# A change to a kernel

A Trainium2 kernel in Tile. Each change is traced through the code before it is run; then its result is given, and at the end why.

## The inputs

From the reference program:

~~~python
kernel_name = 'mk_prb_d2_jaxref_r4_e6f30c'
~~~

The reference program's inputs, by name, type and shape:

~~~text
L0_attn_x: float32 [8, 512, 256]
L0_attn_Wq: float32 [256, 1024]
L0_attn_bq: float32 [1024]
L0_attn_Wk: float32 [256, 1024]
L0_attn_bk: float32 [1024]
L0_attn_Wv: float32 [256, 1024]
L0_attn_bv: float32 [1024]
L0_attn_Wo: float32 [1024, 256]
L0_attn_bo: float32 [256]
L0_ffn_weight_int8: int8 [256, 256]
L0_ffn_weight_scale: float32 [256, 1]
L0_ffn_bias: float32 [256]
L1_attn_compare_left: float32 [256, 64]
L1_attn_compare_right: float32 [256, 64]
L1_attn_threshold: float32 [1]
L1_attn_gate_bias: float32 [1]
L1_ffn_W_r: float32 [256, 256]
L1_ffn_W_k: float32 [256, 256]
L1_ffn_W_v: float32 [256, 256]
L1_ffn_mu_r: float32 [256]
L1_ffn_mu_k: float32 [256]
~~~

## The kernel

This version passes the check below.

~~~python
from contextlib import ExitStack
import concourse.bass as bass
import concourse.tile as tile
from concourse import mybir
from concourse.masks import make_causal_mask, make_identity
from concourse._compat import with_exitstack
F32 = mybir.dt.float32
BF16 = mybir.dt.bfloat16
I8 = mybir.dt.int8
AF = mybir.ActivationFunctionType
ALU = mybir.AluOpType
AX = mybir.AxisListType
PSUM = bass.MemoryType.PSUM
P = 128
B, S, D = 8, 512, 256
H, L = 16, 64
NT = S // P
NK = D // P
NG = H // 4
NP = H // 2
KC = 64
WARM = 13
LN_EPS = 1e-5
Q_EPS = 1e-5
MASKED = -8e9
BIG = 3.0e38
Q = 32
NH = NP // 4
UNITS = ((15,), (14, 0), (13, 1), (12, 2), (11, 3), (10, 4), (9, 5), (8, 6), (7,))
RUNS = (UNITS[0:2], UNITS[2:4], UNITS[4:6], UNITS[6:8], UNITS[8:9])
PLACE = {i: n for n, i in enumerate(i for us in UNITS for i in us)}
BIAS = 2 * S
TURNS = BIAS + 3 * NP
ROUND = 12582912.0
@with_exitstack
def two_layers(
    ctx: ExitStack, tc, x, turns, Wq, Wk, Wv, Wo, w8, rows, sides, second, gates, out,
):
    nc = tc.nc
    const = ctx.enter_context(tc.tile_pool(name="const", bufs=1))
    big = ctx.enter_context(tc.tile_pool(name="big", bufs=2))
    small = ctx.enter_context(tc.tile_pool(name="small", bufs=8))
    xpool = ctx.enter_context(tc.tile_pool(name="xpool", bufs=1))
    far = ctx.enter_context(tc.tile_pool(name="far", bufs=1, space=bass.MemoryType.DRAM))
    ps = ctx.enter_context(tc.tile_pool(name="ps", bufs=8, space=PSUM))
    def bank(name):
        return ps.tile([P, S], F32, tag="b", name=name)
    def whole(name, columns=S):
        t = big.tile([P, NK * (S + 1)], F32, tag="big", name=name)
        return t[:, : NK * columns].rearrange("p (k n) -> p k n", k=NK)
    def tokens(b):
        return x[b].rearrange("(t p) c -> p t c", p=P)
    def output_tile(name):
        return xpool.tile([P, NT, D], F32, tag="x1", name=name, bufs=3)
    x1_far = [far.tile([P, NT * D], F32, name=f"x1f_{b}") for b in range(B)]
    xn_far = [far.tile([P, NK * S], F32, name=f"xnf_{b}") for b in range(B)]
    def load_x(b, parts=1):
        t = xpool.tile([P, NT, D], F32, tag="x", name=f"x_{b}")
        for h in range(parts):
            rows = slice(h * NT // parts, (h + 1) * NT // parts)
            nc.sync.dma_start(t[:, rows, :], tokens(b)[:, rows, :])
        return t
    cs = const.tile([P, TURNS], F32, name="cs")
    wqkv = [const.tile([P, NG, NK, 4 * L], F32, name=f"w{n}") for n in "qkv"]
    def load_group(which, g, n=1):
        nc.sync.dma_start(wqkv[which][:, g : g + n], (Wq, Wk, Wv)[which][:, g : g + n])
    x_next = [load_x(0, 2)]
    load_group(0, 0)
    load_group(1, 0)
    nc.sync.dma_start(cs, turns)
    load_group(0, 1)
    load_group(1, 1)
    load_group(2, 0, 2)
    load_group(0, 2, 2)
    load_group(1, 2, 2)
    load_group(2, 2, 2)
    ident = const.tile([P, P], F32, name="ident")
    make_identity(nc, ident)
    warm = bank("warm")
    for _ in range(WARM):
        nc.tensor.matmul(warm[:, :P], ident, ident, start=True, stop=True)
    cmask = const.tile([P, S], F32, name="cmask")
    nc.gpsimd.memset(cmask, 0.0)
    for j in range(4):
        own = cmask[j * Q : j * Q + Q, S - Q :]
        nc.gpsimd.affine_select(
            out=own, in_=own, compare_op=ALU.is_ge, fill=MASKED, base=0,
            pattern=[[-1, Q]], channel_multiplier=1,
        )
    mhalf = const.tile([P, NT], F32, name="mhalf")
    nc.gpsimd.memset(mhalf, -0.5)
    crl = const.tile([P, NK, 2 * KC], F32, name="crl")
    w2 = wqkv[1].rearrange("p g k n -> p (g k n)")[:, : 3 * NK * D].rearrange(
        "p (j k n) -> p j k n", j=3, k=NK
    )
    gs = const.tile([P, 2 * NK + 2], F32, name="gs")
    nmus = const.tile([P, 2 * NK], F32, name="nmus")
    tg = gs[:, 2 * NK :]
    w8b = const.tile([P, NK, D], BF16, name="w8b")
    rw = const.tile([P, 3, D], F32, name="rw")
    bob = rw[:, 1, :]
    xs = const.tile([P, 2], F32, name="xs")
    def load_second():
        nc.scalar.dma_start(crl, sides.rearrange("(k p) n -> p k n", p=P))
        nc.scalar.dma_start(gs, gates)
    def spread_second():
        nc.vector.tensor_scalar(crl[:, :, :KC], crl[:, :, :KC], 1.0 / D**0.5, None, ALU.mult)
        nc.vector.tensor_scalar(nmus, gs[:, : 2 * NK], -1.0, 1.0, ALU.mult, ALU.add)
    def statistics(src, name, parts=1):
        st = small.tile([P, NT, 6], F32, tag="st", name=f"st_{name}", bufs=2)
        mv = small.tile([P, NT, 2], F32, tag="mv", name=f"mv_{name}", bufs=2)
        ve = small.tile([P, NT], F32, tag="ve", name=f"ve_{name}", bufs=2)
        rstd = small.tile([P, NT], F32, tag="rstd", name=f"rstd_{name}", bufs=2)
        for h in range(parts):
            rows = slice(h * NT // parts, (h + 1) * NT // parts)
            for t in range(NT)[rows]:
                nc.vector.bn_stats(st[:, t, :], src[:, t, :])
            for t in range(NT)[rows]:
                nc.vector.bn_aggr(mv[:, t, :], st[:, t, :])
            nc.vector.tensor_scalar(ve[:, rows], mv[:, rows, 1], LN_EPS, None, ALU.add)
            nc.gpsimd.tensor_tensor(rstd[:, rows], ve[:, rows], mhalf[:, rows], ALU.pow)
        return mv, rstd
    def normalise(src, dst, stats):
        mv, rstd = stats
        for t in range(NT):
            nc.vector.tensor_scalar(
                dst[:, t, :], src[:, t, :], mv[:, t, 0:1], rstd[:, t : t + 1],
                ALU.subtract, ALU.mult,
            )
    x1s = {}
    def fetch_output(b, dst):
        x1s[b] = dst
        nc.sync.dma_start(dst.rearrange("p t n -> p (t n)"), x1_far[b])
    def fetch_input(b, r):
        nc.sync.dma_start(r.rearrange("p a n -> p (a n)"), xn_far[b])
        return r
    def quantise(b, r, xq):
        r = r.rearrange("p a n -> p (a n)")
        xq_ = xq.rearrange("p k n -> p (k n)")
        nc.vector.tensor_scalar(r, r, xs[:, 1:2], ROUND, ALU.mult, ALU.add)
        nc.vector.tensor_scalar(xq_, r, -ROUND, -128.0, ALU.add, ALU.max)
        nc.vector.tensor_scalar(xq_, xq_, 127.0, None, ALU.min)
    def add_quantised(b, half, xq, u):
        rows = slice(2 * half, 2 * half + 2)
        acc = bank(f"acc_{b}_{half}").rearrange("p (j n) -> p j n", j=2)
        for j in range(2):
            tok = bass.ts(2 * half + j, P)
            for k in range(NK):
                nc.tensor.matmul(
                    acc[:, j, :], xq[:, k, tok], w8b[:, k, :], start=(k == 0), stop=(k == NK - 1)
                )
        u = u.rearrange("p (j n) -> p j n", j=2)
        for j in range(2):
            nc.vector.scalar_tensor_tensor(
                u[:, j, :], acc[:, j, :], xs[:, 0:1], rw[:, 0, :], ALU.mult, ALU.mult
            )
        nc.gpsimd.tensor_tensor(x1s[b][:, rows, :], x1s[b][:, rows, :], u, ALU.add)
    xns, xts, mixed, lr, pcs, sums = {}, {}, {}, {}, {}, {}
    def norm(b, dst):
        xns[b] = dst
        stats = statistics(x1s[b], f"b{b}")
        return lambda: normalise(x1s[b], dst, stats)
    def turn_input(b, dst):
        nc.vector.memset(dst[:, :, 0:1], 0.0)
        for k in range(NK):
            pb = bank(f"pyt_{b}_{k}")
            for t in range(NT):
                nc.tensor.transpose(
                    pb[:, bass.ts(t, P)], xns[b][:, t, bass.ts(k, P)], ident
                )
            nc.scalar.copy(dst[:, k, 1:], pb)
        xts[b] = dst
    def sides_of(b, one, two):
        pb = bank(f"plr_{b}")
        for k in range(NK):
            nc.tensor.matmul(
                pb, crl[:, k, :], xts[b][:, k, 1:], start=(k == 0), stop=(k == NK - 1)
            )
        nc.scalar.copy(one, pb)
        nc.sync.dma_start(two[:KC, :], one[KC:, :])
        nc.sync.dma_start(two[KC:, :], one[:KC, :])
        lr[b] = one, two
    first_sides = wqkv[0].rearrange("p g k n -> p (g k n)")[:, : 2 * S].rearrange(
        "p (t s) -> p t s", t=2
    )
    with ExitStack() as c0:
        c0.enter_context(tc.manual_schedule())
        def pool(name, bufs, **kw):
            return c0.enter_context(tc.tile_pool(name=name, bufs=bufs, **kw))
        work = pool("work", 1)
        qk = pool("qk", 4)
        prob = pool("prob", 4)
        attp = pool("att", 4)
        away = pool("away", 2, space=bass.MemoryType.DRAM)
        def line(name):
            return work.tile([P, S], F32, tag="w", name=name, bufs=2)
        wo = work.tile([P, NP, D], F32, name="wo")
        rest = {}
        def load_rest():
            rest[0] = work.tile([P, NK, D // 4], mybir.dt.int32, tag="xq", name="w8i")
            for dst, src in (
                (wo, Wo.rearrange("(c p) n -> p c n", p=P)),
                (rest[0], w8.rearrange("(k p) n -> p k n", p=P)),
                (rw, rows.to_broadcast([P, 3 * D]).rearrange("p (r n) -> p r n", r=3)),
            ):
                nc.scalar.dma_start(dst, src)
        def spread_rest():
            nc.vector.tensor_copy(w8b, rest.pop(0).bitcast(I8))
            nc.gpsimd.tensor_tensor(bob, bob, rw[:, 2, :], ALU.add)
        xnT = {}
        amax = work.tile([P, B], F32, name="amax")
        normed, seen = {}, {}
        def look_at(b):
            xt = x_next.pop(0)
            seen[b] = xt, statistics(xt, f"a{b}", parts=2 if b == 0 else 1)
        def prepare(b):
            xt, stats = seen.pop(b)
            normalise(xt, xt, stats)
            normed[b] = xt
        def transpose_x(b):
            xn = normed.pop(b)
            xnT[b] = whole(f"xnT_{b}")
            for k in range(NK):
                pb = bank(f"pxt_{b}_{k}")
                for t in range(NT):
                    nc.tensor.transpose(
                        pb[:, bass.ts(t, P)], xn[:, t, bass.ts(k, P)], ident
                    )
                nc.scalar.copy(xnT[b][:, k, :], pb)
            nc.sync.dma_start(xn_far[b], xnT[b].rearrange("p k n -> p (k n)"))
            nc.vector.tensor_reduce(
                amax[:, b : b + 1], xn, AX.XY, ALU.max, apply_absolute_value=True
            )
        spread = {}
        def greatest():
            m = small.tile([P, 1], F32, tag="m", name="m", bufs=1)
            nc.vector.tensor_reduce(m, amax, AX.X, ALU.max)
            spread[0] = line("mm")[:, :P]
            nc.vector.tensor_copy(spread[0], m.to_broadcast([P, P]))
        def scale_of_x():
            pb = bank("pmax")
            nc.tensor.transpose(pb[:, :P], spread.pop(0), ident)
            g = small.tile([P, 1], F32, tag="g", name="g", bufs=1)
            nc.vector.tensor_reduce(g, pb[:, :P], AX.X, ALU.max)
            nc.vector.tensor_scalar(xs[:, 0:1], g, 1.0 / 127.0, Q_EPS, ALU.mult, ALU.max)
            nc.vector.reciprocal(xs[:, 1:2], xs[:, 0:1])
        atts = {}
        def fetch(b):
            x1s[b] = output_tile(f"x1_{b}")
            nc.sync.dma_start(x1s[b], tokens(b))
        def add_biases(b):
            for t in range(NT):
                nc.gpsimd.tensor_tensor(x1s[b][:, t, :], x1s[b][:, t, :], bob, ALU.add)
        def finish(at):
            b, g = divmod(at, NH)
            for half in range(2):
                rows = slice(2 * half, 2 * half + 2)
                pw = bank(f"pw_{at}_{half}").rearrange("p (j n) -> p j n", j=2)
                for j in range(2):
                    tok = bass.ts(2 * half + j, P)
                    for p in range(4):
                        nc.tensor.matmul(
                            pw[:, j, :], atts[at, p][:, tok], wo[:, 4 * g + p, :],
                            start=(p == 0), stop=(p == 3),
                        )
                nc.vector.tensor_tensor(x1s[b][:, rows, :], pw, x1s[b][:, rows, :], ALU.add)
            if g == NH - 1:
                nc.sync.dma_start(x1_far[b], x1s[b].rearrange("p t n -> p (t n)"))
        heads_of, vs = {}, {}
        evicted, stores = {}, {}
        def project_qk(at, which):
            b, g = divmod(at, NG)
            w = wqkv[which]
            l, y = (
                work.tile([P, 2, S], F32, tag=tag, name=f"{tag}_{at}_{which}", bufs=2) for tag in "ly"
            )
            for t in range(2):
                pb = bank(f"pq_{at}_{which}_{t}")
                for k in range(NK):
                    nc.tensor.matmul(
                        pb, w[:, g, k, bass.ts(t, P)], xnT[b][:, k, :],
                        start=(k == 0), stop=(k == NK - 1),
                    )
                bias = BIAS + which * NP + 2 * g + t
                nc.scalar.activation(l[:, t, :], pb, AF.Identity, bias=cs[:, bias : bias + 1])
            for n in range(4):
                nc.sync.dma_start(y[bass.ts(n ^ 1, Q)], l[bass.ts(n, Q)])
            evicted[at, which] = l, y
        def turn_qk(at, which):
            l, y = evicted.pop((at, which))
            h = qk.tile([P, 2, S], F32, tag=f"h{which}", name=f"h_{at}_{which}")
            for dst, src, table in ((h, l, cs[:, :S]), (y, y, cs[:, S : 2 * S])):
                nc.vector.tensor_tensor(
                    dst, src, table[:, None, :].to_broadcast([P, 2, S]), ALU.mult
                )
            nc.gpsimd.tensor_tensor(h, h, y, ALU.add)
            heads_of[at, which] = h
        def project_v(at):
            b, g = divmod(at, NH)
            stores[at] = away.tile([4, P, NT * P], F32, tag="v", name=f"va_{at}")
            for half in range(2):
                v = work.tile([P, 4, 2, P], F32, tag="v", name=f"v_{at}_{half}", bufs=2)
                for j in range(2):
                    pb = bank(f"pv_{at}_{half}_{j}")
                    for k in range(NK):
                        nc.tensor.matmul(
                            pb.rearrange("p (g n) -> p g n", g=2),
                            xnT[b][:, k, bass.ts(2 * half + j, P)],
                            wqkv[2][:, 2 * g : 2 * g + 2, k, :],
                            start=(k == 0), stop=(k == NK - 1),
                        )
                    nc.scalar.copy(v[:, :, j, :], pb.rearrange("p (r n) -> p r n", r=4))
                nc.sync.dma_start(
                    stores[at][:, :, half * 2 * P : half * 2 * P + 2 * P].rearrange("r p n -> p r n"),
                    v.rearrange("p r t n -> p r (t n)"),
                )
        def load_v(at):
            there = stores.pop(at)
            vs[at] = work.tile([P, 4, NT, P], F32, tag="vr", name=f"vr_{at}")
            for j in range(4):
                nc.sync.dma_start(
                    vs[at][j * Q : j * Q + Q].rearrange("p c t n -> p c (t n)"),
                    there[j].rearrange("(c k) n -> k c n", c=4),
                )
        scored, chances, turned, sums_of, weighed = {}, {}, {}, {}, {}
        def scores(at, run):
            for us in RUNS[run]:
                banks = [bank(f"sc_{at}_{us[0]}_{e}") for e in range(2)]
                col = 0
                for i in us:
                    n = Q * (i + 1)
                    scored[at, i] = [b[:, col : col + n] for b in banks]
                    for j in range(4):
                        q, k = (heads_of[2 * at + j // 2, which] for which in range(2))
                        for e in range(2):
                            rows = slice(e * L, e * L + L)
                            nc.tensor.matmul(
                                scored[at, i][e][j * Q : j * Q + Q, :],
                                q[rows, j % 2, bass.ts(i, Q)], k[rows, j % 2, :n],
                                start=True, stop=True,
                            )
                    col += n
        def soften(at, run):
            if at not in sums_of:
                sums_of[at] = [
                    small.tile([P, 2 * len(PLACE)], F32, tag=f"{n}16", name=f"{n}_{at}", bufs=2)
                    for n in ("nm", "sm", "rs")
                ]
            nm, sm, _ = sums_of[at]
            for us in RUNS[run]:
                p = prob.tile([P, 2, S], F32, tag="p", name=f"p_{at}_{us[0]}")
                col = 0
                for i in us:
                    n = Q * (i + 1)
                    chances[at, i] = p[:, :, col : col + n]
                    for e, sc in enumerate(scored.pop((at, i))):
                        c = 2 * PLACE[i] + e
                        nc.vector.tensor_tensor_reduce(
                            p[:, e, col : col + n], sc, cmask[:, S - n :], -1.0 / L**0.5, BIG,
                            ALU.add, ALU.min, nm[:, c : c + 1],
                        )
                        nc.scalar.activation(
                            p[:, e, col : col + n], p[:, e, col : col + n], AF.Exp,
                            bias=nm[:, c : c + 1], scale=-1.0, accum_out=sm[:, c : c + 1],
                        )
                    col += n
        def divide(at, run):
            _, sm, rs = sums_of[at]
            for us in RUNS[run]:
                first = 2 * PLACE[us[0]]
                which = slice(first, first + 2 * len(us))
                nc.vector.reciprocal(rs[:, which], sm[:, which])
                for i in us:
                    for e in range(2):
                        c = 2 * PLACE[i] + e
                        p = chances[at, i][:, e, :]
                        nc.gpsimd.tensor_scalar(p, p, rs[:, c : c + 1], 1.0, ALU.mult, ALU.mult)
        def pitch(c):
            return NT * 4 - 4 * c - 1
        def turn(at, run):
            if at not in turned:
                turned[at] = [
                    prob.tile([P, 2, 4 * pitch(c) + 1, Q], F32, tag=f"t{c}", name=f"t_{at}_{c}", bufs=1)
                    for c in range(NT)
                ]
            for i in (i for us in RUNS[run] for i in us):
                p = chances.pop((at, i))
                for c in range(i // 4 + 1):
                    n = min(4, i + 1 - 4 * c)
                    at_ = i - 4 * c
                    nc.vector.transpose(
                        turned[at][c][:, :, at_ : at_ + (n - 1) * pitch(c) + 1 : pitch(c), :],
                        p[:, :, c * P : c * P + n * Q].rearrange("p e (c n) -> p e c n", n=Q),
                    )
        def weigh(at):
            t = turned.pop(at)
            banks = [bank(f"av_{at}_{j}") for j in range(4)]
            for i in range(S // Q):
                c, m = divmod(i, 4)
                for j in range(4):
                    rows = slice(j * Q, j * Q + Q)
                    for e in range(2):
                        nc.tensor.matmul(
                            banks[j][e * L : e * L + L, i * Q :],
                            vs[at][rows, m, c, bass.ts(e, L)],
                            t[c][rows, e, m * pitch(c) + m : m * pitch(c) + NT * 4 - 4 * c, :],
                            start=(i == 0), stop=(i == S // Q - 1),
                        )
            weighed[at] = banks
        def keep_weighed(at):
            g = at % NH
            for j, av in enumerate(weighed.pop(at)):
                atts[at, j] = attp.tile([P, S], F32, tag="att", name=f"att_{at}_{j}")
                bv = BIAS + 2 * NP + 4 * g + j
                nc.scalar.activation(atts[at, j], av, AF.Identity, bias=cs[:, bv : bv + 1])
        last = B * NH - 1
        def project(at, which):
            for half in range(2):
                project_qk(2 * at + half, which)
        look_at(0)
        prepare(0)
        transpose_x(0)
        x_next.append(load_x(1))
        project_qk(0, 0)
        project_qk(0, 1)
        turn_qk(0, 0)
        project_qk(1, 0)
        turn_qk(0, 1)
        project_qk(1, 1)
        turn_qk(1, 0)
        project_v(0)
        turn_qk(1, 1)
        load_v(0)
        project_qk(2, 0)
        look_at(1)
        prepare(1)
        project_qk(2, 1)
        for at in range(last + 2):
            b, g = divmod(at, NH)
            run = at <= last
            ahead = at + 1 <= last
            late = last - 1 <= at <= last
            if g == 0 and run:
                fetch(b)
            if late:
                fetch_output(at - last + 1, output_tile(f"x1e_{at}"))
            if last - 2 <= at < last:
                xnl = fetch_input(
                    at - last + 2, xpool.tile([P, NT, D], F32, tag="x", name=f"xnl_{at}")
                )
            if run:
                scores(at, 0)
            if at >= 1:
                turn(at - 1, 4)
            if run:
                soften(at, 0)
            if at == 0:
                turn_qk(2, 0)
                load_rest()
                load_second()
            else:
                weigh(at - 1)
                keep_weighed(at - 1)
            if ahead:
                turn_qk(2 * at + 2, 1)
            if 0 < at <= last:
                load_v(at)
            if run:
                divide(at, 0)
            if at == 0:
                project_qk(3, 1)
                project_qk(3, 0)
            elif ahead:
                turn_qk(2 * at + 3, 1)
            if run:
                scores(at, 1)
                soften(at, 1)
            if at == 0:
                turn_qk(3, 1)
                turn_qk(3, 0)
            if run:
                turn(at, 0)
            if g == 1 and b + 2 < B:
                look_at(b + 2)
            if run:
                divide(at, 1)
            if 0 < at < last:
                project(at + 1, 0)
            if run:
                scores(at, 2)
                soften(at, 2)
            if 0 < at < last:
                turn_qk(2 * at + 2, 0)
            if run:
                turn(at, 1)
                divide(at, 2)
            if g == 1 and b + 2 < B:
                prepare(b + 2)
            if late:
                finish(at - 1)
            elif ahead:
                project_v(at + 1)
            if run:
                scores(at, 3)
                soften(at, 3)
            if 0 < at < last:
                turn_qk(2 * at + 3, 0)
            if run:
                turn(at, 2)
                divide(at, 3)
            if g == 0 and b + 1 < B:
                transpose_x(b + 1)
                if b + 2 < B:
                    x_next.append(load_x(b + 2))
            if at >= 1 and not late:
                finish(at - 1)
            if at == last:
                for half in range(2):
                    add_quantised(1, half, xq, line(f"u_1_{half}"))
                first_norm()
                turn_input(0, whole("yt_0", S + 1))
            if run:
                scores(at, 4)
                soften(at, 4)
                turn(at, 3)
            if at + 2 <= last:
                project(at + 2, 1)
            elif ahead:
                project_v(at + 1)
            if run:
                divide(at, 4)
            if at == 0:
                spread_rest()
                spread_second()
            if g == 0 and run:
                add_biases(b)
            if at == last - 3:
                greatest()
            elif at == last - 2:
                scale_of_x()
                xq = work.tile([P, NK, S], BF16, tag="xq", name="xq_0")
                quantise(0, xnl, xq)
            elif at == last - 1:
                for half in range(2):
                    add_quantised(0, half, xq, line(f"u_0_{half}"))
                xq = work.tile([P, NK, S], BF16, tag="xq", name="xq_1")
                quantise(1, xnl, xq)
                nc.sync.dma_start(w2, second.rearrange("j (k p) n -> p j k n", p=P))
                first_norm = norm(0, whole("yn_0").rearrange("p k (t n) -> p (k t) n", n=D))
            elif at == last:
                second_norm = norm(1, xpool.tile([P, NT, D], F32, tag="x", name="yn_1"))
                sides_of(0, first_sides[:, 0, :], first_sides[:, 1, :])
                second_norm()
    with ExitStack() as c1:
        c1.enter_context(tc.manual_schedule(engines={mybir.EngineType.PE}))
        def pool(name, bufs, **kw):
            return c1.enter_context(tc.tile_pool(name=name, bufs=bufs, **kw))
        act = pool("act", 2)
        def fetch_late(b):
            fetch_output(b, act.tile([P, NT, D], F32, tag="x1", name=f"x1l_{b}", bufs=4))
            xq = act.tile([P, NK, S], BF16, tag="xq", name=f"xq_{b}")
            quantise(b, fetch_input(b, act.tile([P, NK, S], F32, tag="xnl", name=f"xnl_{b}")), xq)
            return xq
        def complete(b, xq):
            for half in range(2):
                add_quantised(b, half, xq, act.tile([P, S], F32, tag="u", name=f"u_{b}_{half}"))
        def mix(b):
            xt, mixed[b] = xts[b], []
            for s in (1, 0):
                mx = act.tile([P, NK, S], F32, tag=f"mix{s}", name=f"mix_{b}_{s}")
                for k in range(NK):
                    nc.scalar.activation(
                        mx[:, k, :], xt[:, k, :S], AF.Copy, scale=nmus[:, s * NK + k : s * NK + k + 1]
                    )
                    nc.vector.scalar_tensor_tensor(
                        mx[:, k, :], xt[:, k, 1:], gs[:, s * NK + k : s * NK + k + 1], mx[:, k, :],
                        ALU.mult, ALU.add,
                    )
                mixed[b].append(mx)
        def compare(b):
            one, two = lr.pop(b)
            es = act.tile([P, NT, S], F32, tag="e", name=f"e_{b}")
            nm = small.tile([P, NT], F32, tag="nm4", name=f"nm4_{b}", bufs=2)
            nb = small.tile([P, NT], F32, tag="nb4", name=f"nb4_{b}", bufs=2)
            sm = small.tile([P, NT], F32, tag="sm4", name=f"sm4_{b}", bufs=2)
            rs = small.tile([P, NT], F32, tag="rs4", name=f"rs4_{b}", bufs=2)
            cs_ = [bank(f"c_{b}_{i}") for i in range(NT)]
            for i in range(NT):
                left, right = (one, two) if i % 2 == 0 else (two, one)
                rows = slice(i % 2 * KC, i % 2 * KC + KC)
                nc.tensor.matmul(
                    cs_[i], left[rows, bass.ts(i, P)], right[rows, :], start=True, stop=True
                )
            for i, c in enumerate(cs_):
                nc.vector.tensor_reduce(nm[:, i : i + 1], c, AX.X, ALU.max, negate=True)
                if i % 2:
                    two_ = slice(i - 1, i + 1)
                    nc.vector.tensor_scalar(
                        nb[:, two_], nm[:, two_], tg[:, 1:2], tg[:, 1:2], ALU.subtract, ALU.add
                    )
            for i, c in enumerate(cs_):
                e = es[:, i, :]
                nc.scalar.activation(
                    e, c, AF.Exp, bias=nb[:, i : i + 1], accum_out=sm[:, i : i + 1]
                )
                nc.vector.scalar_tensor_tensor(
                    e, c, tg[:, 0:1], e, ALU.is_gt, ALU.mult
                )
            nc.vector.reciprocal(rs, sm)
            pcs[b], sums[b] = es, rs
        def key(b):
            xk = mixed[b][0]
            kk = act.tile([P, NK, S], F32, tag="kk", name=f"kk_{b}")
            for m in range(NK):
                pb = bank(f"pk_{b}_{m}")
                for k in range(NK):
                    nc.tensor.matmul(
                        pb, w2[:, 1, k, bass.ts(m, P)], xk[:, k, :],
                        start=(k == 0), stop=(k == NK - 1),
                    )
                nc.scalar.activation(kk[:, m, :], pb, AF.Relu)
                nc.gpsimd.tensor_tensor(kk[:, m, :], kk[:, m, :], kk[:, m, :], ALU.mult)
            return kk
        def gate(b):
            xr = mixed.pop(b)[1]
            r = act.tile([P, NT, D], F32, tag="r", name=f"gate_{b}")
            for half in range(2):
                pb = bank(f"pg_{b}_{half}").rearrange("p (j n) -> p j n", j=2)
                for j in range(2):
                    for k in range(NK):
                        nc.tensor.matmul(
                            pb[:, j, :], xr[:, k, bass.ts(2 * half + j, P)], w2[:, 0, k, :],
                            start=(k == 0), stop=(k == NK - 1),
                        )
                nc.scalar.activation(r[:, 2 * half : 2 * half + 2, :], pb, AF.Sigmoid)
            return r
        def value(b, r, kk):
            x1 = x1s[b]
            for half in range(2):
                rows = slice(2 * half, 2 * half + 2)
                pb = bank(f"pvv_{b}_{half}").rearrange("p (j n) -> p j n", j=2)
                for j in range(2):
                    for k in range(NK):
                        nc.tensor.matmul(
                            pb[:, j, :], kk[:, k, bass.ts(2 * half + j, P)], w2[:, 2, k, :],
                            start=(k == 0), stop=(k == NK - 1),
                        )
                nc.vector.tensor_tensor(r[:, rows, :], pb, r[:, rows, :], ALU.mult)
                nc.gpsimd.tensor_tensor(r[:, rows, :], r[:, rows, :], x1[:, rows, :], ALU.add)
        def end(b, r):
            es, rs, xn = pcs.pop(b), sums.pop(b), xns.pop(b)
            y = act.tile([P, NT, D], F32, tag="y", name=f"y_{b}")
            pt = act.tile([P, NT, NT, P], F32, tag="ptc", name=f"ptc_{b}")
            for i in range(NT):
                tr = bank(f"trc_{b}_{i}").rearrange("p (m n) -> p m n", m=NT)
                for m in range(NT):
                    nc.tensor.transpose(tr[:, m, :], es[:, i, bass.ts(m, P)], ident)
                if i % 2 == 0:
                    nc.scalar.copy(pt[:, i], tr)
                else:
                    nc.vector.tensor_copy(pt[:, i], tr)
            each = 1 if b == B - 1 else 2
            dst = out[b].rearrange("(t p) c -> p t c", p=P)
            for at in range(0, NT, each):
                po = bank(f"po_{b}_{at}").rearrange("p (j n) -> p j n", j=2)
                for j in range(each):
                    for m in range(NT):
                        nc.tensor.matmul(
                            po[:, j, :], pt[:, at + j, m, :], xn[:, m, :],
                            start=(m == 0), stop=(m == NT - 1),
                        )
                for j in range(each):
                    i = at + j
                    nc.vector.scalar_tensor_tensor(
                        y[:, i, :], po[:, j, :], rs[:, i : i + 1], r[:, i, :],
                        ALU.mult, ALU.add,
                    )
                nc.sync.dma_start(dst[:, at : at + each, :], y[:, at : at + each, :])
        mix(0)
        xq = fetch_late(2)
        for b in range(B):
            compare(b)
            kk = key(b)
            if b + 1 < B:
                turn_input(b + 1, act.tile([P, NK, S + 1], F32, tag="xt", name=f"yt_{b + 1}"))
            r = gate(b)
            if b + 1 < B:
                sides_of(
                    b + 1, act.tile([P, S], F32, tag="lr", name=f"lr_{b + 1}"),
                    act.tile([P, S], F32, tag="rl", name=f"rl_{b + 1}"),
                )
            value(b, r, kk)
            if b + 2 < B:
                complete(b + 2, xq)
            if b + 3 < B:
                xq = fetch_late(b + 3)
            if b + 1 < B:
                mix(b + 1)
            if b + 2 < B:
                norm(b + 2, act.tile([P, NT, D], F32, tag="xn", name=f"yn_{b + 2}", bufs=3))()
            end(b, r)
def _layouts(i):
    import numpy as np
    def groups(a):
        return np.asarray(a).reshape(NK, P, NG, 4 * L).transpose(1, 2, 0, 3)
    def heads(a, n):
        return np.asarray(a).reshape(n, H, L // 2, 2).transpose(0, 1, 3, 2).reshape(n, H * L)
    def cols(a):
        return np.asarray(a).reshape(-1, P).T
    def side(names, axis):
        return np.concatenate([np.asarray(i[n]) for n in names], axis=axis)
    angle = np.arange(S, dtype=np.float32)[None, :] * (
        np.float32(1.0)
        / np.float32(10000.0) ** (np.float32(2.0) * np.arange(L // 2, dtype=np.float32) / np.float32(L))
    )[:, None]
    return {
        "x": i["L0_attn_x"],
        "turns": np.concatenate(
            [np.tile(np.cos(angle), (4, 1)),
             np.tile(np.concatenate([-np.sin(angle), np.sin(angle)]), (2, 1)),
             cols(heads(i["L0_attn_bq"], 1)), cols(heads(i["L0_attn_bk"], 1)), cols(i["L0_attn_bv"])],
            axis=1,
        ),
        "Wq": groups(heads(i["L0_attn_Wq"], D)), "Wk": groups(heads(i["L0_attn_Wk"], D)),
        "Wv": groups(i["L0_attn_Wv"]), "Wo": i["L0_attn_Wo"],
        "w8": np.ascontiguousarray(np.asarray(i["L0_ffn_weight_int8"]).T).view(np.int32),
        "rows": np.concatenate(
            [np.asarray(i[n]).reshape(1, D) for n in ("L0_ffn_weight_scale", "L0_ffn_bias", "L0_attn_bo")],
            axis=1,
        ),
        "sides": side(("L1_attn_compare_left", "L1_attn_compare_right"), 1),
        "second": np.stack([np.asarray(i[f"L1_ffn_W_{n}"]).T for n in "rkv"]),
        "gates": np.concatenate(
            [cols(i["L1_ffn_mu_r"]), cols(i["L1_ffn_mu_k"]),
             np.tile(side(("L1_attn_threshold", "L1_attn_gate_bias"), 0).reshape(1, 2), (P, 1))],
            axis=1,
        ),
    }
def kernel(**inputs):
    import numpy as np
    import concourse.bacc as bacc
    from concourse.bass_utils import run_bass_kernel_spmd
    nc = bacc.Bacc("TRN2", target_bir_lowering=False, num_devices=1)
    arrays, args = {}, []
    for name, a in _layouts(inputs).items():
        a = np.ascontiguousarray(a)
        arrays[f"in_{name}"] = a
        args.append(
            nc.dram_tensor(f"in_{name}", a.shape, mybir.dt.from_np(a.dtype), kind="ExternalInput").ap()
        )
    args.append(nc.dram_tensor("out_0", (B, S, D), F32, kind="ExternalOutput").ap())
    with tile.TileContext(nc) as tc:
        two_layers(tc, *args)
    r = run_bass_kernel_spmd(nc, [arrays], core_ids=[0])
    return r.results[0]["out_0"]
~~~

## The check

Each version is built for the chip and then run in the instruction-level simulator with its race detector on. The run must end, and the outputs must be finite and agree with the reference within bounds. A version can fail by a data race, a semaphore race, a deadlock, NaN or inf, wrong values, a read of memory that it has not written, or a refusal by the build. The simulator fills memory that was never written with NaN and refuses most reads of bytes that still belong to an earlier tile. Tile gives a tile its slot at its first write; tiles of one tag take their slots in the order in which the code first writes them, while other ready work may be reordered; a deadlock over slots is found when the kernel is built. The race detector takes semaphore waits and drains, with what follows from them, as order. Queue order serves between TensorE's matmuls and transposes, except in the row-tile case below; on another engine it does not order a compute instruction's write after an earlier compute instruction's read, whatever the distance. It also counts as data races, when nothing orders them, two engines on one PSUM bank and 32-partition quadrant, reads included; two matmuls from different row tiles of one tiling mode into one bank and quadrant; and two Pool instructions in which different Q7 cores both read or both write the same 16 partitions, the cores being counted from each operand's start partition. A wait on an engine's compute instruction covers its earlier compute instructions. Most reads of SBUF or PSUM bytes last written under another tensor's name are refused, padding included.

## Change 1, to the kernel above

~~~diff
--- before.py
+++ after.py
@@ -71,9 +71,6 @@
     load_group(0, 1)
     load_group(1, 1)
     load_group(2, 0, 2)
-    load_group(0, 2, 2)
-    load_group(1, 2, 2)
-    load_group(2, 2, 2)
     ident = const.tile([P, P], F32, name="ident")
     make_identity(nc, ident)
     warm = bank("warm")
@@ -137,9 +134,9 @@
     def quantise(b, r, xq):
         r = r.rearrange("p a n -> p (a n)")
         xq_ = xq.rearrange("p k n -> p (k n)")
-        nc.vector.tensor_scalar(r, r, xs[:, 1:2], ROUND, ALU.mult, ALU.add)
-        nc.vector.tensor_scalar(xq_, r, -ROUND, -128.0, ALU.add, ALU.max)
-        nc.vector.tensor_scalar(xq_, xq_, 127.0, None, ALU.min)
+        nc.gpsimd.tensor_scalar(r, r, xs[:, 1:2], ROUND, ALU.mult, ALU.add)
+        nc.gpsimd.tensor_scalar(xq_, r, -ROUND, -128.0, ALU.add, ALU.max)
+        nc.gpsimd.tensor_scalar(xq_, xq_, 127.0, 127.0, ALU.min, ALU.min)
     def add_quantised(b, half, xq, u):
         rows = slice(2 * half, 2 * half + 2)
         acc = bank(f"acc_{b}_{half}").rearrange("p (j n) -> p j n", j=2)
@@ -217,6 +214,9 @@
             xt, stats = seen.pop(b)
             normalise(xt, xt, stats)
             normed[b] = xt
+            nc.vector.tensor_reduce(
+                amax[:, b : b + 1], xt, AX.XY, ALU.max, apply_absolute_value=True
+            )
         def transpose_x(b):
             xn = normed.pop(b)
             xnT[b] = whole(f"xnT_{b}")
@@ -228,9 +228,6 @@
                     )
                 nc.scalar.copy(xnT[b][:, k, :], pb)
             nc.sync.dma_start(xn_far[b], xnT[b].rearrange("p k n -> p (k n)"))
-            nc.vector.tensor_reduce(
-                amax[:, b : b + 1], xn, AX.XY, ALU.max, apply_absolute_value=True
-            )
         spread = {}
         def greatest():
             m = small.tile([P, 1], F32, tag="m", name="m", bufs=1)
@@ -420,139 +417,156 @@
         look_at(0)
         prepare(0)
         transpose_x(0)
-        x_next.append(load_x(1))
         project_qk(0, 0)
         project_qk(0, 1)
         turn_qk(0, 0)
         project_qk(1, 0)
         turn_qk(0, 1)
+        x_next.append(load_x(1))
         project_qk(1, 1)
+        for which in (1, 0, 2):
+            load_group(which, 2, 2)
         turn_qk(1, 0)
         project_v(0)
         turn_qk(1, 1)
-        load_v(0)
-        project_qk(2, 0)
         look_at(1)
         prepare(1)
         project_qk(2, 1)
-        for at in range(last + 2):
+        project_qk(2, 0)
+        scores(0, 0)
+        soften(0, 0)
+        turn_qk(2, 1)
+        divide(0, 0)
+        project_qk(3, 1)
+        load_v(0)
+        load_rest()
+        load_second()
+        turn_qk(2, 0)
+        project_qk(3, 0)
+        scores(0, 1)
+        soften(0, 1)
+        turn(0, 0)
+        divide(0, 1)
+        for at in range(last):
             b, g = divmod(at, NH)
-            run = at <= last
-            ahead = at + 1 <= last
-            late = last - 1 <= at <= last
-            if g == 0 and run:
-                fetch(b)
-            if late:
-                fetch_output(at - last + 1, output_tile(f"x1e_{at}"))
-            if last - 2 <= at < last:
-                xnl = fetch_input(
-                    at - last + 2, xpool.tile([P, NT, D], F32, tag="x", name=f"xnl_{at}")
-                )
-            if run:
+            two = at + 2 <= last
+            if at >= 1:
+                if g == 0 and b < B - 1:
+                    fetch(b)
+                if at in (last - 3, last - 2):
+                    s_ = at - last + 3
+                    fetch_output(s_, output_tile(f"x1e_{s_}"))
+                    xnl = fetch_input(s_, work.tile([P, NK, S], F32, tag="xnl", name=f"xnl_{s_}"))
                 scores(at, 0)
-            if at >= 1:
                 turn(at - 1, 4)
-            if run:
                 soften(at, 0)
-            if at == 0:
-                turn_qk(2, 0)
-                load_rest()
-                load_second()
-            else:
+                if at == last - 3:
+                    scale_of_x()
                 weigh(at - 1)
                 keep_weighed(at - 1)
-            if ahead:
                 turn_qk(2 * at + 2, 1)
-            if 0 < at <= last:
                 load_v(at)
-            if run:
                 divide(at, 0)
-            if at == 0:
-                project_qk(3, 1)
-                project_qk(3, 0)
-            elif ahead:
                 turn_qk(2 * at + 3, 1)
-            if run:
+                if at == last - 2:
+                    first_norm = norm(0, whole("yn_0").rearrange("p k (t n) -> p (k t) n", n=D))
                 scores(at, 1)
                 soften(at, 1)
-            if at == 0:
-                turn_qk(3, 1)
-                turn_qk(3, 0)
-            if run:
                 turn(at, 0)
             if g == 1 and b + 2 < B:
                 look_at(b + 2)
-            if run:
+            if at >= 1:
                 divide(at, 1)
-            if 0 < at < last:
                 project(at + 1, 0)
-            if run:
-                scores(at, 2)
-                soften(at, 2)
-            if 0 < at < last:
+            elif at == 0:
+                project_v(1)
+            if at in (last - 3, last - 2):
+                xq = work.tile([P, NK, S], BF16, tag="xq", name=f"xq_{s_}")
+                quantise(s_, xnl, xq)
+            if at == 0:
+                turn_qk(3, 1)
+            scores(at, 2)
+            soften(at, 2)
+            if at >= 1:
                 turn_qk(2 * at + 2, 0)
-            if run:
-                turn(at, 1)
-                divide(at, 2)
+            turn(at, 1)
+            divide(at, 2)
             if g == 1 and b + 2 < B:
                 prepare(b + 2)
-            if late:
-                finish(at - 1)
-            elif ahead:
+            if at >= 1:
                 project_v(at + 1)
-            if run:
-                scores(at, 3)
-                soften(at, 3)
-            if 0 < at < last:
-                turn_qk(2 * at + 3, 0)
-            if run:
-                turn(at, 2)
-                divide(at, 3)
-            if g == 0 and b + 1 < B:
+            else:
+                transpose_x(1)
+                x_next.append(load_x(2))
+            scores(at, 3)
+            soften(at, 3)
+            turn_qk(2 * at + 3, 0)
+            turn(at, 2)
+            divide(at, 3)
+            if g == 0 and 1 <= b < B - 1:
                 transpose_x(b + 1)
                 if b + 2 < B:
                     x_next.append(load_x(b + 2))
-            if at >= 1 and not late:
+            if at in (last - 3, last - 2):
+                for half in range(2):
+                    add_quantised(s_, half, xq, line(f"u_{s_}_{half}"))
+            if 1 <= at < last - 1:
                 finish(at - 1)
-            if at == last:
-                for half in range(2):
-                    add_quantised(1, half, xq, line(f"u_1_{half}"))
+            if at == last - 2:
                 first_norm()
-                turn_input(0, whole("yt_0", S + 1))
-            if run:
-                scores(at, 4)
-                soften(at, 4)
-                turn(at, 3)
-            if at + 2 <= last:
+            scores(at, 4)
+            soften(at, 4)
+            turn(at, 3)
+            if two:
                 project(at + 2, 1)
-            elif ahead:
-                project_v(at + 1)
-            if run:
-                divide(at, 4)
+            divide(at, 4)
             if at == 0:
                 spread_rest()
                 spread_second()
-            if g == 0 and run:
+                fetch(0)
+            if g == 0 and b < B - 1:
                 add_biases(b)
-            if at == last - 3:
+            if at == last - 4:
                 greatest()
-            elif at == last - 2:
-                scale_of_x()
-                xq = work.tile([P, NK, S], BF16, tag="xq", name="xq_0")
-                quantise(0, xnl, xq)
             elif at == last - 1:
-                for half in range(2):
-                    add_quantised(0, half, xq, line(f"u_0_{half}"))
-                xq = work.tile([P, NK, S], BF16, tag="xq", name="xq_1")
-                quantise(1, xnl, xq)
                 nc.sync.dma_start(w2, second.rearrange("j (k p) n -> p j k n", p=P))
-                first_norm = norm(0, whole("yn_0").rearrange("p k (t n) -> p (k t) n", n=D))
-            elif at == last:
-                second_norm = norm(1, xpool.tile([P, NT, D], F32, tag="x", name="yn_1"))
-                sides_of(0, first_sides[:, 0, :], first_sides[:, 1, :])
-                second_norm()
+        at = last
+        scores(at, 0)
+        soften(at, 0)
+        finish(at - 2)
+        fetch(B - 1)
+        turn(at - 1, 4)
+        scores(at, 1)
+        divide(at, 0)
+        soften(at, 1)
+        weigh(at - 1)
+        keep_weighed(at - 1)
+        load_v(at)
+        divide(at, 1)
+        scores(at, 2)
+        turn_input(0, whole("yt_0", S + 1))
+        turn(at, 0)
+        soften(at, 2)
+        turn(at, 1)
+        scores(at, 3)
+        divide(at, 2)
+        add_biases(B - 1)
+        soften(at, 3)
+        scores(at, 4)
+        turn(at, 2)
+        soften(at, 4)
+        divide(at, 3)
+        finish(at - 1)
+        turn(at, 3)
+        divide(at, 4)
+        sides_of(0, first_sides[:, 0, :], first_sides[:, 1, :])
+        turn(at, 4)
+        weigh(at)
+        keep_weighed(at)
+        norm(1, xpool.tile([P, NT, D], F32, tag="x", name="yn_1"))()
+        finish(at)
     with ExitStack() as c1:
-        c1.enter_context(tc.manual_schedule(engines={mybir.EngineType.PE}))
+        c1.enter_context(tc.manual_schedule())
         def pool(name, bufs, **kw):
             return c1.enter_context(tc.tile_pool(name=name, bufs=bufs, **kw))
         act = pool("act", 2)
@@ -564,19 +578,18 @@
         def complete(b, xq):
             for half in range(2):
                 add_quantised(b, half, xq, act.tile([P, S], F32, tag="u", name=f"u_{b}_{half}"))
-        def mix(b):
-            xt, mixed[b] = xts[b], []
-            for s in (1, 0):
-                mx = act.tile([P, NK, S], F32, tag=f"mix{s}", name=f"mix_{b}_{s}")
-                for k in range(NK):
-                    nc.scalar.activation(
-                        mx[:, k, :], xt[:, k, :S], AF.Copy, scale=nmus[:, s * NK + k : s * NK + k + 1]
-                    )
-                    nc.vector.scalar_tensor_tensor(
-                        mx[:, k, :], xt[:, k, 1:], gs[:, s * NK + k : s * NK + k + 1], mx[:, k, :],
-                        ALU.mult, ALU.add,
-                    )
-                mixed[b].append(mx)
+        def mix(b, s):
+            mx = act.tile([P, NK, S], F32, tag=f"mix{s}", name=f"mix_{b}_{s}")
+            for k in range(NK):
+                nc.scalar.activation(
+                    mx[:, k, :], xts[b][:, k, :S], AF.Copy,
+                    scale=nmus[:, s * NK + k : s * NK + k + 1],
+                )
+                nc.vector.scalar_tensor_tensor(
+                    mx[:, k, :], xts[b][:, k, 1:], gs[:, s * NK + k : s * NK + k + 1], mx[:, k, :],
+                    ALU.mult, ALU.add,
+                )
+            mixed[b, s] = mx
         def compare(b):
             one, two = lr.pop(b)
             es = act.tile([P, NT, S], F32, tag="e", name=f"e_{b}")
@@ -609,7 +622,7 @@
             nc.vector.reciprocal(rs, sm)
             pcs[b], sums[b] = es, rs
         def key(b):
-            xk = mixed[b][0]
+            xk = mixed.pop((b, 1))
             kk = act.tile([P, NK, S], F32, tag="kk", name=f"kk_{b}")
             for m in range(NK):
                 pb = bank(f"pk_{b}_{m}")
@@ -622,7 +635,7 @@
                 nc.gpsimd.tensor_tensor(kk[:, m, :], kk[:, m, :], kk[:, m, :], ALU.mult)
             return kk
         def gate(b):
-            xr = mixed.pop(b)[1]
+            xr = mixed.pop((b, 0))
             r = act.tile([P, NT, D], F32, tag="r", name=f"gate_{b}")
             for half in range(2):
                 pb = bank(f"pg_{b}_{half}").rearrange("p (j n) -> p j n", j=2)
@@ -634,22 +647,19 @@
                         )
                 nc.scalar.activation(r[:, 2 * half : 2 * half + 2, :], pb, AF.Sigmoid)
             return r
-        def value(b, r, kk):
-            x1 = x1s[b]
-            for half in range(2):
-                rows = slice(2 * half, 2 * half + 2)
-                pb = bank(f"pvv_{b}_{half}").rearrange("p (j n) -> p j n", j=2)
-                for j in range(2):
-                    for k in range(NK):
-                        nc.tensor.matmul(
-                            pb[:, j, :], kk[:, k, bass.ts(2 * half + j, P)], w2[:, 2, k, :],
-                            start=(k == 0), stop=(k == NK - 1),
-                        )
-                nc.vector.tensor_tensor(r[:, rows, :], pb, r[:, rows, :], ALU.mult)
-                nc.gpsimd.tensor_tensor(r[:, rows, :], r[:, rows, :], x1[:, rows, :], ALU.add)
-        def end(b, r):
-            es, rs, xn = pcs.pop(b), sums.pop(b), xns.pop(b)
-            y = act.tile([P, NT, D], F32, tag="y", name=f"y_{b}")
+        def value(b, half, r, kk):
+            rows = slice(2 * half, 2 * half + 2)
+            pb = bank(f"pvv_{b}_{half}").rearrange("p (j n) -> p j n", j=2)
+            for j in range(2):
+                for k in range(NK):
+                    nc.tensor.matmul(
+                        pb[:, j, :], kk[:, k, bass.ts(2 * half + j, P)], w2[:, 2, k, :],
+                        start=(k == 0), stop=(k == NK - 1),
+                    )
+            nc.vector.tensor_tensor(r[:, rows, :], pb, r[:, rows, :], ALU.mult)
+            nc.gpsimd.tensor_tensor(r[:, rows, :], r[:, rows, :], x1s[b][:, rows, :], ALU.add)
+        def turn_chances(b):
+            es = pcs.pop(b)
             pt = act.tile([P, NT, NT, P], F32, tag="ptc", name=f"ptc_{b}")
             for i in range(NT):
                 tr = bank(f"trc_{b}_{i}").rearrange("p (m n) -> p m n", m=NT)
@@ -659,24 +669,31 @@
                     nc.scalar.copy(pt[:, i], tr)
                 else:
                     nc.vector.tensor_copy(pt[:, i], tr)
-            each = 1 if b == B - 1 else 2
-            dst = out[b].rearrange("(t p) c -> p t c", p=P)
-            for at in range(0, NT, each):
+            return pt
+        def end(b, ats, pt, r, y):
+            rs, xn = sums[b], xns[b]
+            for at in ats:
                 po = bank(f"po_{b}_{at}").rearrange("p (j n) -> p j n", j=2)
-                for j in range(each):
+                for j in range(2):
                     for m in range(NT):
                         nc.tensor.matmul(
                             po[:, j, :], pt[:, at + j, m, :], xn[:, m, :],
                             start=(m == 0), stop=(m == NT - 1),
                         )
-                for j in range(each):
+                for j in range(2):
                     i = at + j
                     nc.vector.scalar_tensor_tensor(
                         y[:, i, :], po[:, j, :], rs[:, i : i + 1], r[:, i, :],
                         ALU.mult, ALU.add,
                     )
-                nc.sync.dma_start(dst[:, at : at + each, :], y[:, at : at + each, :])
-        mix(0)
+                    if b == B - 1:
+                        nc.sync.dma_start(out[b].rearrange("(t p) c -> p t c", p=P)[:, i, :], y[:, i, :])
+                if b < B - 1:
+                    nc.sync.dma_start(
+                        out[b].rearrange("(t p) c -> p t c", p=P)[:, at : at + 2, :], y[:, at : at + 2, :]
+                    )
+        mix(0, 1)
+        mix(0, 0)
         xq = fetch_late(2)
         for b in range(B):
             compare(b)
@@ -689,16 +706,23 @@
                     b + 1, act.tile([P, S], F32, tag="lr", name=f"lr_{b + 1}"),
                     act.tile([P, S], F32, tag="rl", name=f"rl_{b + 1}"),
                 )
-            value(b, r, kk)
+                mix(b + 1, 1)
+            value(b, 0, r, kk)
+            if b + 1 < B:
+                mix(b + 1, 0)
+            value(b, 1, r, kk)
+            pt = turn_chances(b)
             if b + 2 < B:
                 complete(b + 2, xq)
+            y = act.tile([P, NT, D], F32, tag="y", name=f"y_{b}")
+            end(b, (0,), pt, r, y)
+            if b + 2 < B:
+                normal = norm(b + 2, act.tile([P, NT, D], F32, tag="xn", name=f"yn_{b + 2}", bufs=3))
             if b + 3 < B:
                 xq = fetch_late(b + 3)
-            if b + 1 < B:
-                mix(b + 1)
+            end(b, (2,), pt, r, y)
             if b + 2 < B:
-                norm(b + 2, act.tile([P, NT, D], F32, tag="xn", name=f"yn_{b + 2}", bufs=3))()
-            end(b, r)
+                normal()
 def _layouts(i):
     import numpy as np
     def groups(a):
~~~

### Trace

1. The diff, hunk by hunk.
 - Head: `load_group(..., 2, 2)` for q, k, v leaves the head.
 - `quantise`: three ops move from VectorE to Pool, the last with `127.0, 127.0, ALU.min, ALU.min`.
 - `prepare`/`transpose_x`: the `amax` reduction moves into `prepare`.
 - First schedule: reordered prologue, loop over `range(last)`, unrolled tail; tags x, x1, big, w, xq, l, y, h0, h1, p, t, v, vr, att, b; new tag `xnl` in `work`.
 - Second phase: `manual_schedule()` on all engines; `mix` split by s; `value` by half; `end` split, with `turn_chances`; last batch uses two-column banks.

2. Weights. Groups 2 and 3 are read from `project_qk(2, 1)` on, and q, k, v groups 2:4 are issued after `project_qk(1, 1)`, earlier in program order. `project_v(0)` reads groups 0:2, loaded at the head. `project_v(1)` at at=0 reads 2:4, loaded. Every byte has its writer ahead.

3. Pool operands of `quantise`. Is a pointer plus an immediate accepted on Pool? `divide` already issues `nc.gpsimd.tensor_scalar(p, p, rs[...], 1.0, ...)`, the same form. All operands are SBUF and start at partition 0, so each Q7 core stays on its 16 partitions. The arithmetic is multiply, add ROUND to an fp32 tile, subtract ROUND, clamp; integers up to 128 are exact in bf16. The second min repeats the first. The Trainium skill gives ordinary Pool elementwise work as fp32, so the values hold.

4. `amax`. `prepare(7)` runs at at=11 (b=5, g=1). `greatest()` runs at at == last-4 = 11, at its end. All eight columns are written first. `scale_of_x` is at 12, before `quantise(0, ...)` at 12. `load_x(1)` waits on the transposes and the reduction of x_0, both earlier.

5. l/y, two slots. (0,0),(0,1); turn (0,0); (1,0); turn (0,1); (1,1); turn (1,0); turn (1,1); (2,1),(2,0); turn (2,1); (3,1); turn (2,0); (3,0). Live are (3,1),(3,0). At at=0 `turn_qk(3, 1)` and `turn_qk(3, 0)` precede `project(2, 1)`. At at=7: turn (16,1),(17,1), project(8,0), turn (16,0),(17,0), project(9,1). At at=14 the pairs (30,1),(31,1) come from at=13, then project(15,0) is turned. Never above two. h0/h1: at at=1 `turn_qk(4, 1)` takes head pair 0's slot, whose last read is `scores(0, 4)`.

6. p, four slots. Prologue: runs 0 and 1 fill four, `turn(0, 0)` frees two. In the loop each soften finds two free. In the tail `soften(15, 0)` precedes `turn(14, 4)`: 1+2=3 live. Then `turn(14, 4)` precedes `soften(15, 1)`: exactly 4. `turn(15, 0)` precedes soften 2, `turn(15, 1)` soften 3, `turn(15, 2)` soften 4. The t tags (one slot) are first written by `turn(15, 0)`, after `weigh(14)`. It fits exactly.

7. Does the delayed finish overrun att (4) or x1 (3)? In the loop finish covers 0 to 12; the tail covers 13, 14, 15. `finish(13)` precedes `keep_weighed(14)`, `finish(14)` precedes `keep_weighed(15)`. For x1: at 12 live are x1_5, x1_6, x1e_0; `finish(11)` stores x1_5, so x1e_1 at 13 has a slot. `fetch(7)` comes after `finish(13)`, which stores x1_6. `add_biases(7)` precedes `finish(14)`. Three slots suffice.

8. big, two slots. `transpose_x(1)` at at=0 takes the second. x_2 at at=2 replaces xnT_0, last read at at=0. yn_0 is written by `first_norm()` at 13; xnT_6 was last read by `project_v(13)` at 12. yt_0 at at=15 replaces xnT_7, last read by `project_v(15)` at 14. `project(2, 1)` at at=0 reads xnT_1, written earlier that trip. x holds x_7 until transposes at 12, then yn_1. `norm(0)` takes statistics at 13, after both additions of batch 0 at 12. Batch 1 is added at 13, before its tail norm.

9. Aliases. w2 overwrites wqkv[1] at 14; the last k projection is `project(15, 1)` at 13. `first_sides` overwrites wqkv[0] in the tail; the last q projection is at 14. No unread weight is lost.

10. Other one-slot tags. vr: each `load_v(at)` follows `weigh(at - 1)`. work xq: w8i is read by `spread_rest` at 0, xq_0 at 12, xq_1 at 13. xnl_0 is consumed by `quantise` at 12 before xnl_1 at 13. away v: va_1 is loaded at 1 before va_2 is stored.

11. SBUF. const: 4192+24576+512+2048+32+1024+32+32+1024+3072+32 = 36576. big 8256, small 1472, xpool 16384: 62688. work with xnl: 4096+8192+2048+32+16384+8192+8192+4096 = 51232. qk 32768, prob 16384+37888, att 8192: 146464 for the scope. Total 209152 bytes. The Trainium skill's SBUF page gives 224-16, about 208 KiB; about 3,700 bytes remain. The second scope, act at 135232, is lower.

12. PSUM, eight banks. A run's scores take at most four, freed by soften. Peak in the tail: `scores(15, 2)` 4 plus `turn_input` 2, with weigh's four already kept; 6. At 12, pmax comes after soften, then weigh takes four. `scores(15, 4)` 2 after soften 3. No bank's reader sits behind a waiting writer.

13. Second phase in program order. x1 (4): in trip b, `fetch_late(b+3)` follows `value(b)`, so b+1, b+2, b+3 are live. xn (3): yn_{b+2} is written after `end(b)`. xt, lr, mix1, mix0 (2): `mix(1, 1)` follows `key(0)`, which popped (0,1); `mix(1, 0)` follows `gate(0)`. The old xq is used by `complete` before the rebinding. For b=5, `complete(7)` runs and no fetch follows; b=7 skips everything guarded. Every consumer precedes its slot's next writer, so the stricter order forms no cycle.

14. The last batch's `po`. j=0's group of four matmuls ends before j=1's start clears bits; the PSUM page says only bits are cleared, not data, so column half 0 stays. VectorE reads after both. `sums[b]` and `xns[b]` remain in place across both `end` calls. Rows i=0..3 are each stored once.

15. Forecast: no ordering, slot or value fault found. The riskiest points are the tail's four p tiles, closed by `turn(at - 1, 4)` standing before `soften(at, 1)`, and the added 4 KiB, closed by 209152 being under about 212,800. Residual doubt is in the builder's acceptance of the Pool min/max forms. A pass is expected.

Verdict before the run: it passes the check (chance of passing: 87 in 100).

### Result

The version passed the check. It also gave the right result on a Trainium2 chip.

## Why change 1 passed

A near version deadlocked:

~~~text
DeadlockException: Deadlock detected!
Tile x1_7_8451 (needed by I-8452, InstDMACopy from kernel.py::247) is waiting for a slot of tag 'x1' of pool 'xpool' (bufs=3); all of that tag's slots are held by x1_6_7223, x1e_0_7225, x1e_1_7841.
If the tiles on a line above must be live at the same time, raise bufs= for their tag or give some of them another tag.
  line 774, in kernel: with tile.TileContext(nc) as tc:
~~~

From that version to this one:

~~~diff
--- before.py
+++ after.py
@@ -425,4 +425,6 @@
         x_next.append(load_x(1))
         project_qk(1, 1)
+        for which in (1, 0, 2):
+            load_group(which, 2, 2)
         turn_qk(1, 0)
         project_v(0)
@@ -431,6 +433,4 @@
         prepare(1)
         project_qk(2, 1)
-        for which in range(3):
-            load_group(which, 2, 2)
         project_qk(2, 0)
         scores(0, 0)
@@ -442,7 +442,7 @@
         load_rest()
         load_second()
+        turn_qk(2, 0)
         project_qk(3, 0)
         scores(0, 1)
-        turn_qk(2, 0)
         soften(0, 1)
         turn(0, 0)
@@ -452,5 +452,5 @@
             two = at + 2 <= last
             if at >= 1:
-                if g == 0:
+                if g == 0 and b < B - 1:
                     fetch(b)
                 if at in (last - 3, last - 2):
@@ -525,5 +525,5 @@
                 spread_second()
                 fetch(0)
-            if g == 0:
+            if g == 0 and b < B - 1:
                 add_biases(b)
             if at == last - 4:
@@ -535,4 +535,5 @@
         soften(at, 0)
         finish(at - 2)
+        fetch(B - 1)
         turn(at - 1, 4)
         scores(at, 1)
@@ -550,4 +551,5 @@
         scores(at, 3)
         divide(at, 2)
+        add_biases(B - 1)
         soften(at, 3)
         scores(at, 4)
~~~

The tightest place is tag `x1`, with `bufs=3`. From at=13 two slots hold x1e_0 and x1e_1, which `value` still reads in the second phase. The third holds x1_6, fetched at at=12. It is stored by `nc.sync.dma_start(x1_far[b], ...)` in `finish(13)`, because 13 = 6·2 + 1 is the `g == NH - 1` turn. The loop runs finish only for `1 <= at < last - 1`, so at=13 is its last, with `finish(12)`. `finish(13)` is the tail's `finish(at - 2)`.

Here `fetch(B - 1)` stands just after that call, and `if g == 0 and b < B - 1:` keeps the loop from fetching batch 7 at at=14. `add_biases(B - 1)` moves along, ahead of `finish(at - 1)`, the first `finish` to add onto x1_7.

The near version fetched under plain `if g == 0:`, so x1_7 was requested at at=14, before `finish(13)`. Its message names x1_7 waiting and x1_6, x1e_0 and x1e_1 as holders. The deciding rule comes from the code and the stated slot rule: under `tc.manual_schedule()` an instruction must not need a slot that only a later instruction on the same engine frees; here the fetch of x1_7 and the store of x1_6 are both on `nc.sync`. The message confirms it. The other differing hunks move weight loads and one turn; they touch no `x1` tile.

The trace in hindsight. The forecast was right. Step 7 decided it: "fetch(7) comes after `finish(13)`, which stores x1_6", the exact order whose reverse deadlocked. Step 15 nevertheless ranked the p tiles and the space total as riskiest and left this place out.
Two slips, harmless. Step 8: "x_2 at at=2 replaces xnT_0"; the tile is xnT_2, written by `transpose_x(2)`. Step 10 lists away's v among "Other one-slot tags"; `away` is a `bass.MemoryType.DRAM` pool, opened with 2, not 1.
Recounted and confirmed: 209152 bytes, about 3,700 left, 135232 for act, the p count of four, the l/y pairs. The run settles the doubt on the Pool min/max forms, and the chip gave the right result too.

To carry over. When a manually scheduled loop's last trips are unrolled and a finishing call is delayed, list the holders of each small-`bufs` tag at every fetch, and, where they fill all its slots, check that a call freeing one of them stands before that fetch.
